# A change to a kernel

A Trainium2 kernel in raw Bass. Each change is traced through the code before it is run; then its result is given, and at the end why.

## The inputs

From the reference program:

~~~python
kernel_name = 'mk_adj_resnorm_d2_adj_128_bf9c23'
~~~

The reference program's inputs, by name, type and shape:

~~~text
x: float32 [8192, 128]
adj: float32 [8192, 8192]
L0_gnn_kernel: float32 [128, 128]
L0_gnn_bias: float32 [128]
L0_gnn_beta: float32 [8192]
L1_gnn_edge_index: int32 [2, 100]
L1_gnn_L: float32 [2, 2]
L1_gnn_mass: float32 [8192]
L1_gnn_evals0: float32 [64]
L1_gnn_evals1: float32 [128]
L1_gnn_diffusion_time: float32 [2, 128]
~~~

## The kernel

This version passes the check below.

~~~python
from contextlib import ExitStack
import concourse.bass as bass
from concourse import mybir
F32 = mybir.dt.float32
F32R = mybir.dt.float32r
ALU = mybir.AluOpType
ACT = mybir.ActivationFunctionType
AX = mybir.AxisListType
P = 128
N = 8192
F = 128
W = 512
TILES = N // P
BLOCKS = N // W
SUB = W // P
CHUNK = SUB * W
HALF = CHUNK // 2
RAW = 8
SPLIT = 4
LEAD = 3
HELD = 2
EPS = 1e-5
LATER = RAW - HELD - LEAD
BODY = [("A", c) for c in range(HELD)]
for i in range(BLOCKS - LEAD - HELD):
    BODY += [("A", HELD + i), ("T", LEAD + i)] if HELD + i < BLOCKS - LATER else [("T", LEAD + i)]
BODY += [("A", c) for c in range(BLOCKS - LEAD, BLOCKS - LATER)]
BODY += [("T", t) for t in range(BLOCKS - HELD, BLOCKS)]
BODY += [("A", BLOCKS - 3), ("T", 0), ("A", BLOCKS - 2), ("A", BLOCKS - 1)] + [("T", t) for t in range(1, LEAD)]
LAST_BODY = [("A", c) for c in range(HELD)]
for i in range(BLOCKS - LEAD - HELD):
    LAST_BODY += [None if i < LEAD else ("A", HELD + i - LEAD), ("T", LEAD + i)]
LAST_BODY += [("T", t) for t in range(BLOCKS - HELD, BLOCKS)]
LAST_BODY += [("A", c) for c in range(BLOCKS - (RAW - HELD), BLOCKS)]
assert BODY.index(("T", BLOCKS - HELD)) == LAST_BODY.index(("T", BLOCKS - HELD)) and len(LAST_BODY) == len(BODY)
L = len(BODY)
assert L == 2 * BLOCKS and BODY.index(("T", BLOCKS - HELD)) + RAW == L and L % RAW == 0
GAP_HEAD = RAW - HELD - LEAD
HEAD = BLOCKS + GAP_HEAD + LEAD
PASSES = BLOCKS - 2
LAST = HEAD + PASSES * L
TAIL = LAST + L
FINAL = TAIL + BLOCKS
ITEMS = [("T", t) for t in range(BLOCKS)] + [None] * GAP_HEAD + [("T", t) for t in range(LEAD)]
ITEMS += BODY * PASSES + LAST_BODY
ITEMS += [("A", c) for c in range(BLOCKS)] + [("Z", g) for g in range(BLOCKS * BLOCKS)]
def is_loaded(n):
    return ITEMS[n] is not None and not (ITEMS[n][0] == "A" and ITEMS[n][1] < HELD)
def is_turned(item):
    return item[0] == "T" and item[1] >= BLOCKS - HELD
LOADS = [sum(is_loaded(n) for n in range(at % RAW, at + 1, RAW)) for at in range(len(ITEMS))]
def running(marks):
    counts, count = [], 0
    for mark in marks:
        count += bool(mark)
        counts.append(count)
    return counts
STEPS = running(item is not None and item[0] == "T" and not is_turned(item) for item in ITEMS)
GPSIMD_LOW = {("A", c) for c in (1, 14, 15)}
BY_GPSIMD = [h == 1 and n < TAIL and ITEMS[n] in GPSIMD_LOW for n in range(len(ITEMS)) for h in range(2)]
LOW_GPSIMD = running(BY_GPSIMD)
LOW_VECTOR = running(ITEMS[u // 2] is not None and not BY_GPSIMD[u] for u in range(len(BY_GPSIMD)))
def missing_after(n):
    count = 0
    while n + 1 + count < len(ITEMS) and ITEMS[n + 1 + count] is None:
        count += 1
    return count
def build(nc, adj_t, adj_n, x_tiles, x_blocks, beta_mass, gnn_kernel, bias, evals0, evals1, times, x1_store, out):
    with ExitStack() as ctx:
        def sb(name, shape, dt=F32):
            return ctx.enter_context(nc.sbuf_tensor(name, shape, dt))
        def pb(name, shape):
            return ctx.enter_context(nc.psum_tensor(name, shape, F32))
        def sem(name):
            return ctx.enter_context(nc.semaphore(name))
        raw = sb("raw", [P, RAW, CHUNK])
        hi = sb("hi", [P, SPLIT, HALF], F32R)
        lo = sb("lo", [P, SPLIT, HALF], F32R)
        w_hi = sb("w_hi", [P, TILES * F], F32R)
        w_lo = sb("w_lo", [P, TILES * F], F32R)
        spec = sb("spec", [P, N])
        y_hi = sb("y_hi", [P, W], F32R)
        y_lo = sb("y_lo", [P, W], F32R)
        xi = sb("xi", [P, W])
        work = sb("work", [P, W])
        rows = sb("rows", [P, 2 * W])
        held_sums = sb("held_sums", [P, SUB, HELD])
        unused = sb("unused", [P, W], mybir.dt.bfloat16)
        k_sb = sb("k_sb", [P, F])
        bias_sb = sb("bias_sb", [P, F])
        ident = sb("ident", [P, P])
        ones = sb("ones", [P, 1])
        t_sb = sb("t_sb", [P, 2])
        bm = sb("bm", [P, 2 * SUB])
        e0 = xi[:, 0:TILES]
        e1 = xi[:, TILES:TILES + P]
        deg = sb("deg", [P, SUB])
        deg_held = sb("deg_held", [P, SUB])
        inv = sb("inv", [P, SUB])
        stats = sb("stats", [P, SUB, 6])
        mean = sb("mean", [P, SUB])
        gap = sb("gap", [P, SUB])
        var = sb("var", [P, SUB])
        root = sb("root", [P, SUB])
        quot = sb("quot", [P, SUB])
        rstd = sb("rstd", [P, SUB])
        shift = sb("shift", [P, SUB])
        res_t = spec[:, 0:2 * W].rearrange("p (b w) -> p b w", b=2)
        x1_in = spec[:, 2 * W:4 * W].rearrange("p (b w) -> p b w", b=2)
        fin = spec[:, 4 * W:6 * W].rearrange("p (b w) -> p b w", b=2)
        acc = pb("acc", [P, W])
        part = pb("part", [P, 2, W])
        turned = pb("turned", [P, 4, W])
        kout = pb("kout", [P, W])
        degp = turned[:, 3, 0:SUB]
        acc_end = [acc, kout]
        s_raw = [sem(f"s_raw{i}") for i in range(RAW)]
        s_hi = sem("s_hi")
        s_lo = sem("s_lo")
        s_lo_pool = sem("s_lo_pool")
        s_half = sem("s_half")
        s_rows = sem("s_rows")
        s_x = [sem(f"s_quarter{i}") for i in range(4)]
        s_whi = sem("s_whi")
        s_wlo = sem("s_wlo")
        s_zero = sem("s_zero")
        s_deg = sem("s_deg")
        s_share = sem("s_share")
        s_held = sem("s_held")
        s_xb = sem("s_xb")
        s_turn = sem("s_turn")
        s_evals = sem("s_evals")
        s_const = sem("s_const")
        s_ones = sem("s_ones")
        s_ident = sem("s_ident")
        s_negt = sem("s_negt")
        s_exp = sem("s_exp")
        s_xi = sem("s_xi")
        s_diag = sem("s_diag")
        s_agg = sem("s_agg")
        s_aggc = sem("s_aggc")
        s_kout = sem("s_kout")
        s_dve = sem("s_dve")
        s_var = sem("s_var")
        s_root = sem("s_root")
        s_y = sem("s_y")
        s_x1 = sem("s_x1")
        s_added = sem("s_added")
        s_norm = sem("s_norm")
        s_xn = sem("s_xn")
        s_yhi = sem("s_yhi")
        s_coef = sem("s_coef")
        s_zt = sem("s_zt")
        s_zhi = sem("s_zhi")
        s_zlo = sem("s_zlo")
        s_res = sem("s_res")
        s_rt = sem("s_rt")
        s_x1in = [sem("s_x1in0"), sem("s_x1in1")]
        s_sum = sem("s_sum")
        s_fin = sem("s_fin")
        s_out = sem("s_out")
        CONSTS = 3
        CHAIN = 11
        CHAIN_END = 8
        FEATURES_AT = BODY.index(("T", 0)) - 1
        CHAIN_AT = L - 4, L - 3, L - 2
        BIAS_AT = FEATURES_AT
        TURN_AT, SUM_AT, ROOT_AT, OUT_AT = 3, 6, 8, 11
        Z_TURN, Z_SPLIT = 11, 14
        out_blocks = out.rearrange("(b k p) f -> b p k f", k=SUB, p=P)
        block = ctx.enter_context(nc.Block())
        def landed(eng, q, m):
            per_pass = 0 if isinstance(m, int) else LOADS[q + L] - LOADS[q]
            eng.wait_ge(s_raw[q % RAW], m * (16 * per_pass) + 16 * LOADS[q])
        def halves(q, m, h):
            return m * (2 * L) + 2 * q + h + 1
        def turns(q, m, h):
            count = sum(item is not None and is_turned(item) for item in ITEMS[:q])
            return m * (2 * HELD) + 2 * count + h + 1
        def wait_low(eng, q, m, h):
            u = 2 * q + h
            done, counts = (s_lo_pool, LOW_GPSIMD) if BY_GPSIMD[u] else (s_lo, LOW_VECTOR)
            per_pass = 0 if isinstance(m, int) else counts[u + 2 * L] - counts[u]
            eng.wait_ge(done, m * per_pass + counts[u])
        def step_for(q, h):
            return 1 + (2 * missing_after(q) if h else 0)
        @block.sync
        def _(sp):
            def load(src, index, q, m):
                in_loop = not isinstance(m, int)
                before = (q + L if in_loop else q) - RAW
                while before >= 0 and ITEMS[before] is None:
                    before -= RAW
                if before >= 0:
                    u = 2 * before + 1
                    if ITEMS[before][0] == "T":
                        done, count, per_pass = s_rows, 2 * STEPS[before], 2 * (BLOCKS - HELD)
                    elif BY_GPSIMD[u]:
                        done, count, per_pass = s_lo_pool, LOW_GPSIMD[u], len(GPSIMD_LOW)
                    elif before < TAIL:
                        done, count, per_pass = s_lo, LOW_VECTOR[u], 2 * L - len(GPSIMD_LOW)
                    else:
                        done, count, per_pass = s_lo, LOW_VECTOR[u], 2 * L
                    sp.wait_ge(done, m * per_pass + count - per_pass if in_loop else count)
                sp.dma_start(raw[:, q % RAW, :], src[bass.ds(index, 1), :, :].rearrange("a p n -> p (a n)"))\
                  .then_inc(s_raw[q % RAW], 16)
            def load_step(t, block_at, q, m):
                if t < BLOCKS - HELD:
                    load(adj_t, block_at + t + HELD, q, m)
                else:
                    load(adj_n, block_at + t + HELD - BLOCKS, q, m)
            for n in range(HEAD):
                if n < 4:
                    quarter = slice(n * N // 4, (n + 1) * N // 4)
                    sp.dma_start(spec[:, quarter], x_tiles[:, quarter]).then_inc(s_x[n], 16)
                if ITEMS[n] is not None:
                    load_step(ITEMS[n][1], BLOCKS * (n >= BLOCKS), n, 0)
            def one_pass(order, q0, m, block_at):
                for q, item in enumerate(order):
                    if item is None:
                        continue
                    kind, t = item
                    if kind == "A":
                        if t >= HELD:
                            load(adj_n, block_at + t, q0 + q, m)
                    else:
                        load_step(t, block_at + (BLOCKS if t >= LEAD else 2 * BLOCKS), q0 + q, m)
            one_pass(BODY, HEAD, 0, 0)
            with sp.Fori(1, PASSES) as m:
                one_pass(BODY, HEAD, m, m * BLOCKS)
            one_pass(LAST_BODY, LAST, 0, PASSES * BLOCKS)
            for c in range(HELD, BLOCKS):
                load(adj_n, (BLOCKS - 1) * BLOCKS + c, TAIL + c, 0)
            def final(q0, m, first):
                for g in range(BLOCKS):
                    load(adj_t, m * (2 * BLOCKS) + first + g, q0 + g, m)
            final(FINAL, 0, 0)
            with sp.Fori(0, (BLOCKS - 2) // 2) as m:
                final(FINAL + BLOCKS, m, BLOCKS)
                final(FINAL + 2 * BLOCKS, m, 2 * BLOCKS)
            final(FINAL + (BLOCKS - 1) * BLOCKS, 0, (BLOCKS - 1) * BLOCKS)
            sp.wait_ge(s_out, 16 * BLOCKS)
            sp.wait_ge(s_x1, 16 * BLOCKS)
        @block.gpsimd
        def _(pool):
            nc.gpsimd.memset(ones[:, :], 1.0).then_inc(s_ones, 1)
            nc.gpsimd.memset(ident[:, :], 0.0).then_inc(s_ident, 1)
            pool.wait_ge(s_ident, 1)
            nc.gpsimd.affine_select(out=ident[:, :], in_=ident[:, :], compare_op=ALU.not_equal, fill=1.0,
                                    base=0, pattern=[[-1, P]], channel_multiplier=1).then_inc(s_ident, 1)
            def add_rows(t, q, m, s):
                landed(pool, q, m)
                before = m * (2 * (BLOCKS - HELD)) + 2 * (STEPS[q] - 1)
                head = isinstance(m, int) and m + s == 0
                first, second = raw[:, q % RAW, 0:HALF], raw[:, q % RAW, HALF:CHUNK]
                if t == 0:
                    if not head:
                        pool.wait_ge(s_deg, m + s)
                    wait_low(pool, q, m, 1)
                    nc.gpsimd.tensor_tensor(rows[:, :], first, second, ALU.add).then_inc(s_rows, 2)
                    return
                pool.wait_ge(s_rows, before)
                nc.gpsimd.tensor_tensor(rows[:, :], rows[:, :], first, ALU.add).then_inc(s_rows, 1)
                pool.wait_ge(s_rows, before + 1)
                wait_low(pool, q, m, 1)
                if head:
                    pool.wait_ge(s_share, t)
                    nc.gpsimd.tensor_tensor(rows[:, 0:W], rows[:, 0:W], second[:, 0:W], ALU.add).then_inc(s_rows, 1)
                else:
                    nc.gpsimd.tensor_tensor(rows[:, :], rows[:, :], second, ALU.add).then_inc(s_rows, 1)
            def low(q, m):
                pool.wait_ge(s_hi, halves(q, m, 1))
                wait_low(pool, q, m, 0)
                u = 2 * q + 1
                nc.gpsimd.tensor_tensor(lo[:, u % SPLIT, :], raw[:, q % RAW, HALF:CHUNK],
                                        hi[:, u % SPLIT, :].bitcast(F32), ALU.subtract).then_inc(s_lo_pool, 1)
            def add_bias(m, s):
                pool.wait_ge(s_agg, m + s + 1)
                nc.gpsimd.tensor_tensor(xi[:, :].rearrange("p (k f) -> p k f", f=F),
                                        xi[:, :].rearrange("p (k f) -> p k f", f=F),
                                        bias_sb[:, :].unsqueeze(1).to_broadcast([P, SUB, F]), ALU.add).then_inc(s_xb, 1)
            pool.wait_ge(s_const, 16 * CONSTS)
            for n in range(HEAD):
                if ITEMS[n] is not None and not is_turned(ITEMS[n]):
                    add_rows(ITEMS[n][1], n, 0, n // BLOCKS)
                if n == BLOCKS:
                    add_bias(0, 0)
            def one_pass(order, q0, m, s):
                for q, item in enumerate(order):
                    if item is not None and item[0] == "T" and not is_turned(item):
                        t = item[1]
                        add_rows(t, q0 + q, m, s + (0 if t >= LEAD else 1))
                    if item in GPSIMD_LOW:
                        low(q0 + q, m)
                    if q == BIAS_AT:
                        add_bias(m, s)
            with pool.Fori(0, PASSES) as m:
                one_pass(BODY, HEAD, m, 1)
            one_pass(LAST_BODY, LAST, 0, BLOCKS - 1)
            pool.wait_ge(s_exp, 2)
            pool.wait_ge(s_y, BLOCKS)
            for c in range(BLOCKS):
                if c:
                    pool.wait_ge(s_coef, 2 * c)
                nc.gpsimd.tensor_tensor(rows[:, 0:W].rearrange("p (k f) -> p k f", f=P),
                                        e1.unsqueeze(1).to_broadcast([P, SUB, P]),
                                        e0[:, c * SUB:(c + 1) * SUB].unsqueeze(2).to_broadcast([P, SUB, P]),
                                        ALU.mult).then_inc(s_coef, 1)
                pool.wait_ge(s_coef, 2 * c + 1)
                pool.wait_ge(s_added, (BLOCKS - 1) * BLOCKS + c + 2)
                nc.gpsimd.tensor_tensor(spec[:, c * W:(c + 1) * W], rows[:, 0:W], spec[:, c * W:(c + 1) * W],
                                        ALU.mult).then_inc(s_coef, 1)
        @block.scalar
        def _(act):
            act.dma_start(k_sb[:, :], gnn_kernel).then_inc(s_const, 16)
            act.dma_start(bias_sb[:, :], bias.partition_broadcast(P)).then_inc(s_const, 16)
            act.dma_start(t_sb[:, :], times).then_inc(s_const, 16)
            def split(q, m, item, between=None):
                turn = is_turned(item)
                if not turn:
                    landed(act, q, m)
                for h in range(2):
                    if not (isinstance(m, int) and 2 * q + h < SPLIT):
                        act.wait_ge(s_half, halves(q, m, h) - SPLIT)
                    if turn:
                        act.wait_ge(s_turn, turns(q, m, h))
                        src = turned[:, 2 * h:2 * h + 2, :].rearrange("p a w -> p (a w)")
                    else:
                        src = raw[:, q % RAW, h * HALF:(h + 1) * HALF]
                    nc.scalar.activation(hi[:, (2 * q + h) % SPLIT, :], src, ACT.Copy).then_inc(s_hi, step_for(q, h))
                    if h == 0 and between is not None:
                        between()
                    if sums:
                        held_row_sum(m, *sums.pop(0))
                if turn:
                    sums.extend((q, item[1] - BLOCKS + HELD, k) for k in range(SUB))
                    held_row_sum(m, *sums.pop(0))
            sums = []
            def held_row_sum(m, q, i, k):
                before = SUB * sum(item is not None and is_turned(item) for item in ITEMS[:q]) + k
                if before > 0:
                    act.wait_ge(s_held, m * (SUB * HELD) + before)
                nc.scalar.activation(unused[:, :], raw[:, q % RAW, k * W:(k + 1) * W], ACT.Copy,
                                     accum_out=held_sums[:, k, i:i + 1]).then_inc(s_held, 1)
            def load_block(m, s):
                if not (isinstance(m, int) and s + m == 0):
                    act.wait_ge(s_y, m + s)
                act.dma_start(xi[:, :], x_blocks[bass.ds(m + s, 1), :, :].rearrange("a p n -> p (a n)"))\
                   .then_inc(s_xi, 16)
                act.dma_start(bm[:, :], beta_mass[bass.ds(m + s, 1), :, :].rearrange("a p n -> p (a n)"))\
                   .then_inc(s_xi, 16)
            def diag(m, s):
                act.wait_ge(s_xi, m * 32 + 32 * (s + 1))
                if not (isinstance(m, int) and s + m == 0):
                    act.wait_ge(s_x1, m * 16 + 16 * s)
                for k in range(SUB):
                    nc.scalar.activation(work[:, k * P:(k + 1) * P], ident[:, :], ACT.Copy,
                                         scale=bm[:, k:k + 1]).then_inc(s_diag, 1)
            def copy_agg(m, s, bank):
                act.wait_ge(s_agg, m + s + 1)
                nc.scalar.activation(work[:, :], bank, ACT.Copy).then_inc(s_aggc, 1)
            def take_root(m, nth):
                act.wait_ge(s_var, m + nth + 1)
                nc.scalar.activation(root[:, :], var[:, :], ACT.Sqrt).then_inc(s_root, 1)
            def normalise(m, s):
                act.wait_ge(s_norm, m + s + 1)
                for k in range(SUB):
                    cols = slice(k * F, (k + 1) * F)
                    nc.scalar.activation(work[:, cols], work[:, cols], ACT.Identity, scale=rstd[:, k:k + 1],
                                         bias=shift[:, k:k + 1]).then_inc(s_xn, 1)
            def mass_high(m, s, last_a):
                act.wait_ge(s_xn, m * SUB + SUB * (s + 1))
                if last_a is not None:
                    act.wait_ge(s_half, last_a)
                for k in range(SUB):
                    cols = slice(k * F, (k + 1) * F)
                    nc.scalar.activation(y_hi[:, cols], work[:, cols], ACT.Copy, scale=bm[:, SUB + k:SUB + k + 1])\
                      .then_inc(s_yhi, 1)
            def store_x1(m, s):
                act.wait_ge(s_y, m + s + 1)
                act.dma_start(x1_store[bass.ds(m + s, 1), :, :].rearrange("a p n -> p (a n)"), work[:, :])\
                   .then_inc(s_x1, 16)
            load_block(0, 0)
            for n in range(HEAD):
                if n < 4:
                    quarter = slice(n * N // 4, (n + 1) * N // 4)
                    act.wait_ge(s_x[n], 16)
                    nc.scalar.activation(w_hi[:, quarter], spec[:, quarter], ACT.Copy).then_inc(s_whi, 1)
                if ITEMS[n] is not None:
                    split(n, 0, ITEMS[n])
                if 7 <= n < 7 + N // HALF:
                    if n == 7:
                        act.wait_ge(s_wlo, 4)
                    here = spec[:, (n - 7) * HALF:(n - 6) * HALF]
                    nc.scalar.activation(here, here, ACT.Copy, scale=0.0)\
                      .then_inc(s_zero if n < 6 + N // HALF else s_added, 1)
                if n == 4:
                    act.wait_ge(s_ident, 2)
                    diag(0, 0)
                if n == HEAD - 2:
                    copy_agg(0, 0, part[:, 0, :])
            while sums:
                held_row_sum(0, *sums.pop(0))
            take_root(0, 0)
            normalise(0, 0)
            mass_high(0, 0, None)
            def one_pass(order, q0, m, s):
                for q, item in enumerate(order):
                    between = None
                    if q == L - 1 and item == BODY[-1]:
                        between = lambda: mass_high(m, s + 1, halves(q0 + BODY.index(("A", BLOCKS - 1)), m, 1))
                    if item is not None:
                        split(q0 + q, m, item, between)
                    if q == 4:
                        store_x1(m, s)
                        load_block(m, s + 1)
                    if q == 10:
                        diag(m, s + 1)
                    if q == FEATURES_AT + 1:
                        copy_agg(m, s + 1, acc[:, :])
                    if q == L - 3:
                        take_root(m, s + 1)
                    if q == L - 2:
                        normalise(m, s + 1)
                if order is LAST_BODY:
                    mass_high(m, s + 1, halves(q0 + L - 1, m, 1))
                assert not sums
            with act.Fori(0, PASSES) as m:
                one_pass(BODY, HEAD, m, 0)
            one_pass(LAST_BODY, LAST, 0, PASSES)
            def split_z(c):
                act.wait_ge(s_zt, c + 1)
                nc.scalar.activation(w_hi[:, c * W:(c + 1) * W], turned[:, c % 4, :], ACT.Copy).then_inc(s_zhi, 1)
            for e in range(2 * BLOCKS):
                split(TAIL + e, 0, ITEMS[TAIL + e])
                if e == 0:
                    store_x1(0, BLOCKS - 1)
                    act.dma_start(e0, evals0.partition_broadcast(P)).then_inc(s_evals, 16)
                    act.dma_start(e1, evals1.partition_broadcast(P)).then_inc(s_evals, 16)
                if e == 1:
                    act.wait_ge(s_negt, 1)
                    act.wait_ge(s_evals, 32)
                    nc.scalar.activation(e0, e0, ACT.Exp, scale=t_sb[:, 0:1]).then_inc(s_exp, 1)
                    nc.scalar.activation(e1, e1, ACT.Exp, scale=t_sb[:, 1:2]).then_inc(s_exp, 1)
                if 0 <= e - Z_SPLIT < BLOCKS:
                    split_z(e - Z_SPLIT)
            def finish(g, m, j, b):
                if g == 0:
                    if j == 0:
                        act.wait_ge(s_zt, BLOCKS)
                        act.wait_ge(s_x1, 16 * BLOCKS)
                    act.dma_start(x1_in[:, b, :], x1_store[bass.ds(m * 2 + j, 1), :, :]
                                  .rearrange("a p n -> p (a n)")).then_inc(s_x1in[b], 16)
                if g == 1:
                    act.wait_ge(s_half, halves(FINAL + (j + 1) * BLOCKS - 1, m, 1))
                    nc.scalar.activation(res_t[:, b, :], acc_end[b][:, :], ACT.Copy).then_inc(s_res, 1)
                if g == ROOT_AT:
                    take_root(m * 2, BLOCKS + j)
                if g == OUT_AT:
                    act.wait_ge(s_fin, m * 2 + j + 1)
                    act.dma_start(out_blocks[bass.ds(m * 2 + j, 1), :, :, :].rearrange("a p k f -> (a p) k f"),
                                  fin[:, b, :].rearrange("p (k f) -> p k f", f=F)).then_inc(s_out, 16)
                if g == BLOCKS - 1:
                    act.wait_ge(s_out, m * 32 + 16 * (j + 1))
            def final(q0, m, j, b):
                for g in range(BLOCKS):
                    split(q0 + g, m, ("Z", g))
                    finish(g, m, j, b)
            with act.Fori(0, (BLOCKS - 2) // 2) as m:
                final(FINAL + BLOCKS, m, 0, 0)
                final(FINAL + 2 * BLOCKS, m, 1, 1)
            final(FINAL + (BLOCKS - 1) * BLOCKS, 0, BLOCKS - 2, 0)
            for g in range(BLOCKS):
                finish(g, 0, BLOCKS - 1, 1)
        @block.vector
        def _(dve):
            chain = [0]
            def link(ins, base):
                chain[0] += 1
                ins.then_inc(s_dve, 1)
                dve.wait_ge(s_dve, base + chain[0])
            def split(q, m, item, between=None):
                for h in range(2):
                    if h == 1 and between is not None:
                        between()
                    if BY_GPSIMD[2 * q + h]:
                        continue
                    dve.wait_ge(s_hi, halves(q, m, h))
                    if is_turned(item):
                        src = turned[:, 2 * h:2 * h + 2, :].rearrange("p a w -> p (a w)")
                    else:
                        src = raw[:, q % RAW, h * HALF:(h + 1) * HALF]
                    nc.vector.tensor_tensor(lo[:, (2 * q + h) % SPLIT, :], src,
                                            hi[:, (2 * q + h) % SPLIT, :].bitcast(F32), ALU.subtract)\
                      .then_inc(s_lo, 1)
            def add_part(m, s, c, q):
                dve.wait_ge(s_half, halves(q, m, 1))
                if True:
                    dve.wait_ge(s_added, m * BLOCKS + s * BLOCKS + c + 1)
                here = spec[:, (c % BLOCKS) * W:(c % BLOCKS + 1) * W]
                nc.vector.tensor_tensor(here, part[:, c % 2, :], here, ALU.add).then_inc(s_added, 1)
            def statistics(src, base):
                for k in range(SUB):
                    ins = nc.vector.bn_stats(stats[:, k, :], src[:, k * F:(k + 1) * F])
                link(ins, base)
                nc.vector.tensor_tensor(mean[:, :], stats[:, :, 1], stats[:, :, 4], ALU.add)
                nc.vector.tensor_tensor(gap[:, :], stats[:, :, 1], stats[:, :, 4], ALU.subtract)
                link(nc.vector.tensor_tensor(var[:, :], stats[:, :, 2], stats[:, :, 5], ALU.add), base)
                nc.vector.tensor_scalar(mean[:, :], mean[:, :], 0.5, None, ALU.mult)
                nc.vector.tensor_scalar(var[:, :], var[:, :], 1.0 / F, EPS, ALU.mult, ALU.add)
                link(nc.vector.scalar_tensor_tensor(out=quot[:, :], in0=gap[:, :], scalar=0.25, in1=gap[:, :],
                                                    op0=ALU.mult, op1=ALU.mult), base)
                nc.vector.tensor_tensor(var[:, :], var[:, :], quot[:, :], ALU.add).then_inc(s_var, 1)
            def reciprocal_root(m, nth, base):
                dve.wait_ge(s_root, m + nth + 1)
                link(nc.vector.reciprocal(rstd[:, :], root[:, :]), base)
                link(nc.vector.scalar_tensor_tensor(out=quot[:, :], in0=var[:, :], scalar=0.5, in1=rstd[:, :],
                                                    op0=ALU.mult, op1=ALU.mult), base)
                link(nc.vector.scalar_tensor_tensor(out=quot[:, :], in0=root[:, :], scalar=0.5, in1=quot[:, :],
                                                    op0=ALU.mult, op1=ALU.add), base)
                link(nc.vector.reciprocal(rstd[:, :], quot[:, :]), base)
            def centre(dst, src, k):
                return nc.vector.tensor_scalar(dst[:, k * F:(k + 1) * F], src[:, k * F:(k + 1) * F],
                                               mean[:, k:k + 1], rstd[:, k:k + 1], ALU.subtract, ALU.mult)
            def layer0(m, s):
                chain[0] = 0
                base = m * CHAIN + s * CHAIN
                dve.wait_ge(s_deg, m + s + 1)
                dve.wait_ge(s_xi, m * 32 + 32 * (s + 1))
                dve.wait_ge(s_held, m * (SUB * HELD) + SUB * HELD * (s + 1))
                nc.vector.tensor_reduce(deg_held[:, :], held_sums[:, :, :], AX.X, ALU.add)
                link(nc.vector.tensor_tensor(deg[:, :], degp, bm[:, 0:SUB], ALU.add), base)
                link(nc.vector.tensor_tensor(deg[:, :], deg[:, :], deg_held[:, :], ALU.add), base)
                link(nc.vector.reciprocal(inv[:, :], deg[:, :]), base)
            def layer0_sum(m, s):
                base = m * CHAIN + s * CHAIN
                dve.wait_ge(s_kout, m + s + 1)
                dve.wait_ge(s_xb, m + s + 1)
                for k in range(SUB):
                    cols = slice(k * F, (k + 1) * F)
                    ins = nc.vector.scalar_tensor_tensor(out=work[:, cols], in0=kout[:, cols], scalar=inv[:, k:k + 1],
                                                         in1=xi[:, cols], op0=ALU.mult, op1=ALU.add)
                link(ins, base)
                statistics(work, base)
            def layer0_normalise(m, s):
                base = m * CHAIN + s * CHAIN
                reciprocal_root(m, s, base)
                nc.vector.scalar_tensor_tensor(out=shift[:, :], in0=mean[:, :], scalar=-1.0, in1=rstd[:, :],
                                               op0=ALU.mult, op1=ALU.mult).then_inc(s_norm, 1)
            def layer0_mass(m, s):
                dve.wait_ge(s_yhi, m * SUB + SUB * (s + 1))
                for k in range(SUB):
                    cols = slice(k * F, (k + 1) * F)
                    ins = nc.vector.scalar_tensor_tensor(out=y_lo[:, cols], in0=work[:, cols],
                                                         scalar=bm[:, SUB + k:SUB + k + 1],
                                                         in1=y_hi[:, cols].bitcast(F32),
                                                         op0=ALU.mult, op1=ALU.subtract)
                ins.then_inc(s_y, 1)
                assert chain[0] == CHAIN
            LAYER0 = [layer0, layer0_sum, layer0_normalise, layer0_mass]
            dve.wait_ge(s_const, 16 * CONSTS)
            nc.vector.tensor_scalar(t_sb[:, :], t_sb[:, :], -1.0, None, ALU.mult).then_inc(s_negt, 1)
            for n in range(HEAD):
                if n < 4:
                    quarter = slice(n * N // 4, (n + 1) * N // 4)
                    dve.wait_ge(s_whi, n + 1)
                    nc.vector.tensor_tensor(w_lo[:, quarter], spec[:, quarter], w_hi[:, quarter].bitcast(F32),
                                            ALU.subtract).then_inc(s_wlo, 1)
                if ITEMS[n] is not None:
                    split(n, 0, ITEMS[n])
                if 1 <= n < BLOCKS - HELD:
                    tile = raw[:, n % RAW, (SUB - 1) * W:SUB * W]
                    if n == 1:
                        nc.vector.tensor_copy(kout[:, :], tile).then_inc(s_share, 1)
                    else:
                        dve.wait_ge(s_share, n - 1)
                        nc.vector.tensor_tensor(kout[:, :], kout[:, :], tile, ALU.add).then_inc(s_share, 1)
                if n == BLOCKS - 1:
                    dve.wait_ge(s_rows, 2 * (BLOCKS - HELD))
                    dve.wait_ge(s_share, BLOCKS - HELD - 1)
                    nc.vector.tensor_tensor(rows[:, W:2 * W], rows[:, W:2 * W], kout[:, :], ALU.add)\
                      .then_inc(s_share, 1)
            for part_of in LAYER0:
                part_of(0, 0)
            dve.wait_ge(s_zero, N // HALF - 1)
            def one_pass(order, q0, m, s):
                for q, item in enumerate(order):
                    if q in CHAIN_AT:
                        LAYER0[CHAIN_AT.index(q)](m, s + 1)
                    between = None
                    if q == L - 1 and item == BODY[-1]:
                        between = lambda: layer0_mass(m, s + 1)
                    last = order[q - 2] if q >= 2 else None
                    add = last is not None and last[0] == "A"
                    if add and item is not None and item[0] == "A":
                        between = lambda: add_part(m, s, last[1], q0 + q - 2)
                    if item is not None:
                        split(q0 + q, m, item, between)
                    if add and not (item is not None and item[0] == "A"):
                        add_part(m, s, last[1], q0 + q - 2)
                for q in range(len(order) - 2, len(order)):
                    if order[q][0] == "A":
                        add_part(m, s, order[q][1], q0 + q)
                if order is LAST_BODY:
                    layer0_mass(m, s + 1)
            with dve.Fori(0, PASSES) as m:
                one_pass(BODY, HEAD, m, 0)
            one_pass(LAST_BODY, LAST, 0, PASSES)
            for e in range(2 * BLOCKS):
                if 0 <= e - 2 < BLOCKS:
                    split(TAIL + e, 0, ITEMS[TAIL + e], lambda: add_part(0, BLOCKS - 1, e - 2, TAIL + e - 2))
                else:
                    split(TAIL + e, 0, ITEMS[TAIL + e])
                if 0 <= e - Z_SPLIT < BLOCKS:
                    c = e - Z_SPLIT
                    dve.wait_ge(s_zhi, c + 1)
                    nc.vector.tensor_tensor(w_lo[:, c * W:(c + 1) * W], turned[:, c % 4, :],
                                            w_hi[:, c * W:(c + 1) * W].bitcast(F32), ALU.subtract).then_inc(s_zlo, 1)
            def finish(g, m, j, b):
                base = BLOCKS * CHAIN + m * (2 * CHAIN_END) + j * CHAIN_END
                if g == SUM_AT:
                    chain[0] = 0
                    dve.wait_ge(s_rt, m * 2 + j + 1)
                    dve.wait_ge(s_x1in[b], m * 16 + 16 * (j // 2 + 1))
                    link(nc.vector.tensor_tensor(x1_in[:, b, :], turned[:, 2 + b, :], x1_in[:, b, :], ALU.add), base)
                    statistics(x1_in[:, b, :], base)
                if g == ROOT_AT:
                    reciprocal_root(m * 2, BLOCKS + j, base)
                    for k in range(SUB):
                        ins = centre(fin[:, b, :], x1_in[:, b, :], k)
                    ins.then_inc(s_fin, 1)
                    assert chain[0] == CHAIN_END
            def final(q0, m, j, b):
                for g in range(BLOCKS):
                    split(q0 + g, m, ("Z", g))
                    finish(g, m, j, b)
            with dve.Fori(0, (BLOCKS - 2) // 2) as m:
                final(FINAL + BLOCKS, m, 0, 0)
                final(FINAL + 2 * BLOCKS, m, 1, 1)
            final(FINAL + (BLOCKS - 1) * BLOCKS, 0, BLOCKS - 2, 0)
            for g in range(BLOCKS):
                finish(g, 0, BLOCKS - 1, 1)
        @block.tensor
        def _(pe):
            def multiply(dst, left_hi, left_lo, first_tile, q, m, start, stop, ahead=None, between=None):
                for h in range(2):
                    at = (2 * q + h) % SPLIT
                    pe.wait_ge(s_hi, halves(q, m, h))
                    for k in range(2):
                        cols = slice((first_tile + 2 * h + k) * P, (first_tile + 2 * h + k + 1) * P)
                        moving = hi[:, at, k * W:(k + 1) * W]
                        nc.tensor.matmul(dst, left_hi[:, cols], moving, start=(start and h == 0 and k == 0), stop=False)
                        nc.tensor.matmul(dst, left_lo[:, cols], moving, start=False, stop=False)
                    wait_low(pe, q, m, h)
                    for k in range(2):
                        cols = slice((first_tile + 2 * h + k) * P, (first_tile + 2 * h + k + 1) * P)
                        ins = nc.tensor.matmul(dst, left_hi[:, cols], lo[:, at, k * W:(k + 1) * W],
                                               start=False, stop=(stop and h == 1 and k == 1))
                    ins.then_inc(s_half, step_for(q, h))
                    if ahead is not None and is_turned(ahead):
                        turn_half(ahead, q + 2, m, h)
                    if between is not None and h == 0:
                        between()
            def turn_half(item, q, m, h):
                landed(pe, q, m)
                if item[1] > BLOCKS - HELD:
                    wait_low(pe, q - 1, m, h)
                for k in range(2):
                    for b in range(SUB):
                        at = b * W + (2 * h + k) * P
                        turn = nc.tensor.transpose(turned[:, 2 * h + k, b * P:(b + 1) * P],
                                                   raw[:, q % RAW, at:at + P], ident[:, :])
                turn.then_inc(s_turn, 1)
            def first_product(t, q, m, s, bank, ahead=None):
                if t == 0 and not (isinstance(m, int) and m + s < 2):
                    pe.wait_ge(s_aggc, m + s)
                multiply(bank, w_hi, w_lo, SUB * ((t + HELD) % BLOCKS), q, m, t == 0, False, ahead)
                if t == BLOCKS - 1:
                    pe.wait_ge(s_diag, m * SUB + SUB * (s + 1))
                    for k in range(SUB):
                        cols = slice(k * P, (k + 1) * P)
                        ins = nc.tensor.matmul(bank[:, cols], xi[:, cols], work[:, cols],
                                               start=False, stop=(k == SUB - 1))
                    ins.then_inc(s_agg, 1)
                    degree_product(m, s)
            def degree_product(m, s):
                pe.wait_ge(s_rows, m * (2 * (BLOCKS - HELD)) + 2 * (BLOCKS - HELD) * (s + 1))
                if isinstance(m, int) and m + s == 0:
                    pe.wait_ge(s_share, BLOCKS - HELD)
                for k in range(SUB):
                    for a in range(2):
                        ins = nc.tensor.matmul(turned[:, 3, k:k + 1], rows[:, a * W + k * P:a * W + (k + 1) * P],
                                               ones[:, :], start=(a == 0), stop=(a == 1))
                ins.then_inc(s_deg, 1)
            def feature_product(m, s):
                pe.wait_ge(s_aggc, m + s + 1)
                for k in range(SUB):
                    cols = slice(k * P, (k + 1) * P)
                    ins = nc.tensor.matmul(kout[:, k * F:(k + 1) * F], work[:, cols], k_sb[:, :], start=True, stop=True)
                ins.then_inc(s_kout, 1)
            def second_product(c, q, m, s, ahead=None, between=None):
                if c == 0:
                    pe.wait_ge(s_y, m + s + 1)
                if c >= 1:
                    pe.wait_ge(s_added, m * BLOCKS + s * BLOCKS + c)
                multiply(part[:, c % 2, :], y_hi, y_lo, 0, q, m, True, True, ahead, between)
            pe.wait_ge(s_const, 16 * CONSTS)
            pe.wait_ge(s_ones, 1)
            pe.wait_ge(s_ident, 2)
            for n in range(HEAD):
                if ITEMS[n] is None:
                    continue
                t = ITEMS[n][1]
                if n < BLOCKS:
                    pe.wait_ge(s_wlo, max(u + HELD for u in range(n + 1) if u < BLOCKS - HELD) // 4 + 1)
                    first_product(t, n, 0, 0, part[:, 0, :], ITEMS[n + 2] if n + 2 < BLOCKS else None)
                else:
                    first_product(t, n, 0, 1, acc[:, :])
                    if t == 0:
                        feature_product(0, 0)
            def one_pass(order, q0, m, s):
                for q, item in enumerate(order):
                    kind, t = item or (None, None)
                    ahead = order[q + 2] if q + 2 < len(order) else None
                    if item is None:
                        pass
                    elif kind == "A":
                        between = (lambda: feature_product(m, s + 1)) if q == FEATURES_AT else None
                        second_product(t, q0 + q, m, s, ahead, between)
                    elif t >= LEAD:
                        first_product(t, q0 + q, m, s + 1, acc[:, :], ahead)
                    else:
                        first_product(t, q0 + q, m, s + 2, acc[:, :], ahead)
            with pe.Fori(0, PASSES) as m:
                one_pass(BODY, HEAD, m, 0)
            one_pass(LAST_BODY, LAST, 0, PASSES)
            for e in range(2 * BLOCKS):
                if e < BLOCKS:
                    second_product(e, TAIL + e, 0, BLOCKS - 1)
                else:
                    pe.wait_ge(s_zlo, e - BLOCKS + 1)
                    multiply(acc[:, :], w_hi, w_lo, SUB * (e - BLOCKS), TAIL + e, 0,
                             e == BLOCKS, e == 2 * BLOCKS - 1)
                c = e - Z_TURN
                if 0 <= c < BLOCKS:
                    pe.wait_ge(s_coef, 2 * (c + 1))
                    if c >= 4:
                        pe.wait_ge(s_zlo, c - 3)
                    for k in range(SUB):
                        at = c * W + k * P
                        turn = nc.tensor.transpose(turned[:, c % 4, k * P:(k + 1) * P], spec[:, at:at + P], ident[:, :])
                    turn.then_inc(s_zt, 1)
            def finish(g, m, j, b):
                if g == TURN_AT:
                    pe.wait_ge(s_res, m * 2 + j + 1)
                    for k in range(SUB):
                        cols = slice(k * P, (k + 1) * P)
                        turn = nc.tensor.transpose(turned[:, 2 + b, cols], res_t[:, b, cols], ident[:, :])
                    turn.then_inc(s_rt, 1)
            def final(q0, m, j, b):
                for g in range(BLOCKS):
                    multiply(acc_end[1 - b][:, :], w_hi, w_lo, SUB * g, q0 + g, m, g == 0, g == BLOCKS - 1)
                    finish(g, m, j, b)
            with pe.Fori(0, (BLOCKS - 2) // 2) as m:
                final(FINAL + BLOCKS, m, 0, 0)
                final(FINAL + 2 * BLOCKS, m, 1, 1)
            final(FINAL + (BLOCKS - 1) * BLOCKS, 0, BLOCKS - 2, 0)
            finish(TURN_AT, 0, BLOCKS - 1, 1)
def kernel(**inputs):
    import numpy as np
    import concourse.bacc as bacc
    from concourse.bass_utils import run_bass_kernel_spmd
    adj = np.asarray(inputs["adj"])
    x = np.asarray(inputs["x"])
    beta_mass = np.stack([np.asarray(inputs["L0_gnn_beta"]), np.asarray(inputs["L1_gnn_mass"])])
    arrays = {
        "adj_t": adj.reshape(BLOCKS, W, BLOCKS, SUB, P).transpose(0, 2, 4, 3, 1).reshape(-1, P, CHUNK),
        "adj_n": adj.reshape(BLOCKS, SUB, P, BLOCKS, W).transpose(0, 3, 2, 1, 4).reshape(-1, P, CHUNK),
        "x_tiles": x.reshape(TILES, P, F).transpose(1, 0, 2).reshape(P, TILES * F),
        "x_blocks": x.reshape(BLOCKS, SUB, P, F).transpose(0, 2, 1, 3).reshape(BLOCKS, P, SUB * F),
        "beta_mass": beta_mass.reshape(2, BLOCKS, SUB, P).transpose(1, 3, 0, 2).reshape(BLOCKS, P, 2 * SUB),
        "gnn_kernel": np.asarray(inputs["L0_gnn_kernel"]),
        "bias": np.asarray(inputs["L0_gnn_bias"]),
        "evals0": np.asarray(inputs["L1_gnn_evals0"]),
        "evals1": np.asarray(inputs["L1_gnn_evals1"]),
        "times": np.asarray(inputs["L1_gnn_diffusion_time"]).T,
    }
    arrays = {name: np.ascontiguousarray(a) for name, a in arrays.items()}
    nc = bacc.Bacc("TRN2", target_bir_lowering=False, num_devices=1)
    args = [nc.dram_tensor(name, a.shape, F32, kind="ExternalInput").ap() for name, a in arrays.items()]
    args.append(nc.dram_tensor("x1_store", (BLOCKS, P, SUB * F), F32).ap())
    args.append(nc.dram_tensor("out", (N, F), F32, kind="ExternalOutput").ap())
    build(nc, *args)
    result = run_bass_kernel_spmd(nc, [arrays], core_ids=[0])
    return result.results[0]["out"]
~~~

## The check

Each version is built for the chip and then run in the instruction-level simulator with its race detector on. The run must end, and the outputs must be finite and agree with the reference within bounds. A version can fail by a data race, a semaphore race, a deadlock, NaN or inf, wrong values, a read of memory that it has not written, or a refusal by the build. The simulator fills memory that was never written with NaN and refuses most reads of bytes that still belong to an earlier tile. The race detector takes semaphore waits and drains, with what follows from them, as order. Queue order serves between TensorE's matmuls and transposes, except in the row-tile case below; on another engine it does not order a compute instruction's write after an earlier compute instruction's read, whatever the distance. It also counts as data races, when nothing orders them, two engines on one PSUM bank and 32-partition quadrant, reads included; two matmuls from different row tiles of one tiling mode into one bank and quadrant; and two Pool instructions in which different Q7 cores both read or both write the same 16 partitions, the cores being counted from each operand's start partition. A wait on an engine's compute instruction covers its earlier compute instructions. Most reads of SBUF or PSUM bytes last written under another tensor's name are refused, padding included.

## Change 1, to the kernel above

~~~diff
--- before.py
+++ after.py
@@ -20,16 +20,16 @@
 LEAD = 3
 HELD = 2
 EPS = 1e-5
-LATER = RAW - HELD - LEAD
 BODY = [("A", c) for c in range(HELD)]
 for i in range(BLOCKS - LEAD - HELD):
-    BODY += [("A", HELD + i), ("T", LEAD + i)] if HELD + i < BLOCKS - LATER else [("T", LEAD + i)]
-BODY += [("A", c) for c in range(BLOCKS - LEAD, BLOCKS - LATER)]
+    BODY += [("A", HELD + i), ("T", LEAD + i)]
 BODY += [("T", t) for t in range(BLOCKS - HELD, BLOCKS)]
 BODY += [("A", BLOCKS - 3), ("T", 0), ("A", BLOCKS - 2), ("A", BLOCKS - 1)] + [("T", t) for t in range(1, LEAD)]
+LEFT_OUT = 3, 6, 9
 LAST_BODY = [("A", c) for c in range(HELD)]
 for i in range(BLOCKS - LEAD - HELD):
-    LAST_BODY += [None if i < LEAD else ("A", HELD + i - LEAD), ("T", LEAD + i)]
+    a = ("A", HELD + i - sum(at < i for at in LEFT_OUT))
+    LAST_BODY += [None if i in LEFT_OUT else a, ("T", LEAD + i)]
 LAST_BODY += [("T", t) for t in range(BLOCKS - HELD, BLOCKS)]
 LAST_BODY += [("A", c) for c in range(BLOCKS - (RAW - HELD), BLOCKS)]
 assert BODY.index(("T", BLOCKS - HELD)) == LAST_BODY.index(("T", BLOCKS - HELD)) and len(LAST_BODY) == len(BODY)
@@ -57,7 +57,7 @@
     return counts
 STEPS = running(item is not None and item[0] == "T" and not is_turned(item) for item in ITEMS)
 GPSIMD_LOW = {("A", c) for c in (1, 14, 15)}
-BY_GPSIMD = [h == 1 and n < TAIL and ITEMS[n] in GPSIMD_LOW for n in range(len(ITEMS)) for h in range(2)]
+BY_GPSIMD = [h == 1 and n < LAST and ITEMS[n] in GPSIMD_LOW for n in range(len(ITEMS)) for h in range(2)]
 LOW_GPSIMD = running(BY_GPSIMD)
 LOW_VECTOR = running(ITEMS[u // 2] is not None and not BY_GPSIMD[u] for u in range(len(BY_GPSIMD)))
 def missing_after(n):
@@ -156,7 +156,6 @@
         s_res = sem("s_res")
         s_rt = sem("s_rt")
         s_x1in = [sem("s_x1in0"), sem("s_x1in1")]
-        s_sum = sem("s_sum")
         s_fin = sem("s_fin")
         s_out = sem("s_out")
         CONSTS = 3
@@ -164,7 +163,6 @@
         CHAIN_END = 8
         FEATURES_AT = BODY.index(("T", 0)) - 1
         CHAIN_AT = L - 4, L - 3, L - 2
-        BIAS_AT = FEATURES_AT
         TURN_AT, SUM_AT, ROOT_AT, OUT_AT = 3, 6, 8, 11
         Z_TURN, Z_SPLIT = 11, 14
         out_blocks = out.rearrange("(b k p) f -> b p k f", k=SUB, p=P)
@@ -197,7 +195,7 @@
                         done, count, per_pass = s_rows, 2 * STEPS[before], 2 * (BLOCKS - HELD)
                     elif BY_GPSIMD[u]:
                         done, count, per_pass = s_lo_pool, LOW_GPSIMD[u], len(GPSIMD_LOW)
-                    elif before < TAIL:
+                    elif before < LAST:
                         done, count, per_pass = s_lo, LOW_VECTOR[u], 2 * L - len(GPSIMD_LOW)
                     else:
                         done, count, per_pass = s_lo, LOW_VECTOR[u], 2 * L
@@ -290,9 +288,9 @@
                     if item is not None and item[0] == "T" and not is_turned(item):
                         t = item[1]
                         add_rows(t, q0 + q, m, s + (0 if t >= LEAD else 1))
-                    if item in GPSIMD_LOW:
+                    if BY_GPSIMD[2 * (q0 + q) + 1]:
                         low(q0 + q, m)
-                    if q == BIAS_AT:
+                    if q == FEATURES_AT:
                         add_bias(m, s)
             with pool.Fori(0, PASSES) as m:
                 one_pass(BODY, HEAD, m, 1)
@@ -495,8 +493,7 @@
                       .then_inc(s_lo, 1)
             def add_part(m, s, c, q):
                 dve.wait_ge(s_half, halves(q, m, 1))
-                if True:
-                    dve.wait_ge(s_added, m * BLOCKS + s * BLOCKS + c + 1)
+                dve.wait_ge(s_added, m * BLOCKS + s * BLOCKS + c + 1)
                 here = spec[:, (c % BLOCKS) * W:(c % BLOCKS + 1) * W]
                 nc.vector.tensor_tensor(here, part[:, c % 2, :], here, ALU.add).then_inc(s_added, 1)
             def statistics(src, base):
@@ -522,7 +519,7 @@
             def centre(dst, src, k):
                 return nc.vector.tensor_scalar(dst[:, k * F:(k + 1) * F], src[:, k * F:(k + 1) * F],
                                                mean[:, k:k + 1], rstd[:, k:k + 1], ALU.subtract, ALU.mult)
-            def layer0(m, s):
+            def layer0_degree(m, s):
                 chain[0] = 0
                 base = m * CHAIN + s * CHAIN
                 dve.wait_ge(s_deg, m + s + 1)
@@ -542,12 +539,12 @@
                                                          in1=xi[:, cols], op0=ALU.mult, op1=ALU.add)
                 link(ins, base)
                 statistics(work, base)
-            def layer0_normalise(m, s):
+            def layer0_scales(m, s):
                 base = m * CHAIN + s * CHAIN
                 reciprocal_root(m, s, base)
                 nc.vector.scalar_tensor_tensor(out=shift[:, :], in0=mean[:, :], scalar=-1.0, in1=rstd[:, :],
                                                op0=ALU.mult, op1=ALU.mult).then_inc(s_norm, 1)
-            def layer0_mass(m, s):
+            def layer0_mass_low(m, s):
                 dve.wait_ge(s_yhi, m * SUB + SUB * (s + 1))
                 for k in range(SUB):
                     cols = slice(k * F, (k + 1) * F)
@@ -557,7 +554,7 @@
                                                          op0=ALU.mult, op1=ALU.subtract)
                 ins.then_inc(s_y, 1)
                 assert chain[0] == CHAIN
-            LAYER0 = [layer0, layer0_sum, layer0_normalise, layer0_mass]
+            LAYER0 = [layer0_degree, layer0_sum, layer0_scales, layer0_mass_low]
             dve.wait_ge(s_const, 16 * CONSTS)
             nc.vector.tensor_scalar(t_sb[:, :], t_sb[:, :], -1.0, None, ALU.mult).then_inc(s_negt, 1)
             for n in range(HEAD):
@@ -589,7 +586,7 @@
                         LAYER0[CHAIN_AT.index(q)](m, s + 1)
                     between = None
                     if q == L - 1 and item == BODY[-1]:
-                        between = lambda: layer0_mass(m, s + 1)
+                        between = lambda: layer0_mass_low(m, s + 1)
                     last = order[q - 2] if q >= 2 else None
                     add = last is not None and last[0] == "A"
                     if add and item is not None and item[0] == "A":
@@ -602,7 +599,7 @@
                     if order[q][0] == "A":
                         add_part(m, s, order[q][1], q0 + q)
                 if order is LAST_BODY:
-                    layer0_mass(m, s + 1)
+                    layer0_mass_low(m, s + 1)
             with dve.Fori(0, PASSES) as m:
                 one_pass(BODY, HEAD, m, 0)
             one_pass(LAST_BODY, LAST, 0, PASSES)
~~~

### Trace

1. Hunks in diff order.
   - `LATER` goes and `BODY` is generated without its conditional. `LEFT_OUT = 3, 6, 9` moves the three `None` entries of `LAST_BODY`. This touches counts taken from `ITEMS`: `LOADS`, `LOW_*`, `missing_after`.
   - `BY_GPSIMD` is cut at `n < LAST` instead of `n < TAIL`. Touches `lo`, `s_lo`, `s_lo_pool`.
   - `s_sum` and `BIAS_AT` are removed.
   - The SP `load` chooses the vector per-pass count by `before < LAST`.
   - Pool calls `low` by `BY_GPSIMD[2 * (q0 + q) + 1]` and adds the bias at `FEATURES_AT`.
   - `if True:` is dropped. The `layer0` functions are renamed in their definitions, in `LAYER0` and in two calls in `one_pass`.

2. Is `BODY` the same list? Old `LATER` = 8-2-3 = 3, and the test is `HELD + i < 13` for i up to 10, so 12 < 13 always holds. The extra range was `range(13, 13)`, which is empty. `BODY` is identical: T14 at 24, T15 at 25, A13 at 26, T0 at 27, A14 at 28, A15 at 29, T1 at 30, T2 at 31. `LATER` has no other use. `FEATURES_AT` stays 26.

3. New `LAST_BODY`:
   - 0 A0, 1 A1, 2 A2, 3 T3, 4 A3, 5 T4, 6 A4, 7 T5, 8 None, 9 T6.
   - 10 A5, 11 T7, 12 A6, 13 T8, 14 None, 15 T9.
   - 16 A7, 17 T10, 18 A8, 19 T11, 20 None, 21 T12, 22 A9, 23 T13.
   - 24 T14, 25 T15, 26..31 A10..A15.
   
   Each A occurs once and in order. Length is 32 and T14 is at 24, so the assertions hold. HEAD = 22, LAST = 470, TAIL = 502.

4. Do `s_hi` and `s_half` stay aligned over the gaps? `step_for(q, 1)` gives 1 + 2·1 at q = 7, 13 and 19. Relative to LAST, T5's second half lifts the count from 15 to 18, which is `halves(8, 1)`. Item 9 then waits for 19 on `s_hi`. ACT's slot wait for item 9, h=0 is `s_half` >= 19-4 = 15, the half u=14. Slot 18%4 = 2 equals 14%4, so the wait covers the right reader. Item 10, h=0 (u=20, slot 0) waits for 17, met at 18, after u=12, the slot's last real user. PE uses the same `step_for`. In the loops, HEAD+31 is followed by A0, so no wrong step is baked in. The gaps close.

5. Does a load overwrite a raw slot still in use? `while before >= 0 and ITEMS[before] is None: before -= RAW`.
   - Load at LAST+16 (slot 6): LAST+8 is None, so `before` = LAST+0, the held A0. It waits for `s_lo` at `LOW_VECTOR[941]`, which is A0's second half. DVE's read there follows ACT's `s_hi`, and ACT's row sums of that slot precede it on ACT.
   - Load at LAST+22 goes back to A4 at 6; load at LAST+28 goes back to A6 at 12. Both are vector halves.
   - T predecessors use `s_rows`, and `add_rows` itself waits on the low half.
   
   `LOADS` skips None and A0/A1 exactly as `one_pass` does, so `landed` counts the DMAs issued. One slot's next DMA starts only after the previous contents were consumed, so its semaphore is not shared by two DMAs in flight. This respects the Trainium skill's DMA page, which warns that two in-flight DMAs on one semaphore can satisfy a wait early.

6. Does `add_part` still run once per A, in order? DVE looks at `order[q - 2]`. A0 is added at q=2, A1 at 3, A2 at 4, A3 at 6. At q=8 the item is None and last is A4: `split` is skipped, and `add and not (...)` still adds A4. At 10 last is None. Then A5 at 12, A6 at 14, A7 at 18, A8 at 20, A9 at 24, A10..A13 at 28..31, and A14, A15 after the loop. The `s_added` waits c+1 are met in sequence.

7. Can PE starve on `s_added`? PE's A(c) needs the add of c-2. A5 at 10 needs A3, added at DVE 6. A6 at 12 needs A4, added at 8. A9 at 22 needs A7, added at 18. A11 at 27 needs A9, added at DVE 24 after T14's low halves. Those need `s_turn`, which PE posts inside item 22. No cycle. A12 at 28 needs A10, added between the halves of DVE 28; the first half needs only ACT's high half, which waits on `s_half` of item 26.

8. The moved low halves. BY_GPSIMD is now false for 471, 500 and 501. DVE's `continue` no longer skips them, Pool's new condition does not issue them, and `wait_low` on PE selects `s_lo` with `LOW_VECTOR`. Each half has exactly one writer. In the loop, `BY_GPSIMD[2*(22+q)+1]` is true at q = 1, 28 and 29, the old set. For None entries it is false. Loop counts are 3 and 61 per pass, unaffected by the cut, since LAST is past the HEAD+2L samples.

9. Is DVE's write of `lo` slot 3 at LAST+1, h=1 ordered after Pool's earlier write and PE's reads? DVE waits `s_hi`; ACT waited `s_half` minus SPLIT; PE had waited for the low half whoever wrote it. The chain is semaphores throughout. The operands (SBUF fp32, output F32R) are the form DVE already takes at other halves. The result is the same subtraction.

10. Possible cycle at the end of the last pass, now that DVE carries A14 and A15 h=1. DVE 28 waits `s_deg` (PE 25) and `s_held`: sums drain 3, 5→4, 2, 0 over items 24..27. DVE 29 waits `s_kout`: PE's feature product inside 26 waits ACT's `copy_agg` after split 27, whose slots need `s_half` only of item 25. DVE 30 waits `s_root`: ACT takes it after split 29, needing PE 27. DVE 30 h=1 waits `s_hi` of (30,1), which needs PE 28. ACT normalises after split 30 on `s_norm`, posted before DVE's split 30. DVE 31 adds A13 after PE 29, then h=1. PE 31 then finishes, ACT's `mass_high` waits `halves(q0 + L - 1, m, 1)`, DVE adds A14 and A15, then takes `s_yhi`. It ends.

11. TAIL loads: TAIL+6 and TAIL+7 follow A14 and A15. `BY_GPSIMD[u]` is false, so `s_lo` with `LOW_VECTOR[u]` is used; without a loop only `count` matters. The `before < LAST` split matters only in loops: the body loop has `before` up to HEAD+55, per pass 61; the final loop has 64, matching 32 items of two vector halves.

12. Pool's later work on `rows` after the last pass waits `s_y` >= 16, which follows `s_deg` through DVE, so dropping its two last `low` calls removes no needed order. ACT's actions at q=4 and q=10 now sit after A3 and A5 instead of None and T entries; `store_x1`, `load_block` and `diag` keep their own waits (`s_y`, `s_xi`, `s_x1`). PE's `ahead` at 22 and 23 still finds T14 and T15.

13. Names: `s_sum` was only defined. `BIAS_AT` equalled `FEATURES_AT`. The removed `if True:` leaves the wait in place. All uses of the renamed functions are renamed.

14. Weighing: no fault remains. The riskiest new access is DVE's low half of A1, A14 and A15 in the last pass. It is closed by `dve.wait_ge(s_hi, halves(q, m, h))` with ACT's `s_half` wait, and by `wait_low` taking its choice from the same `BY_GPSIMD`. The moved gaps are closed by `step_for` and the `before` walk. The forecast is a pass.

Verdict before the run: it passes the check (chance of passing: 95 in 100).

### Result

The version passed the check.

## Why change 1 passed

A near version deadlocked:

~~~text
DeadlockException: Deadlock detected!
simulate(): machine quiescent with 43 timeline(s) still parked — deadlock:
  core 0 I-1343: parked on SemWait { wait: SyncWait { sync_type: semaphore, id: 133, ant_name: Some("s_agg"), wait_mode: sem_ge_imm, wait_value: Some(16), wait_reg: None }, receive_overhead_ns: 35 }
  core 0 I-2104: parked on SemWait { wait: SyncWait { sync_type: semaphore, id: 124, ant_name: Some("s_turn"), wait_mode: sem_ge_imm, wait_value: Some(61), wait_reg: None }, receive_overhead_ns: 8 }
[cut]
~~~

From that version to this one (the hunks that bear on the fault; 11 others are left out):

~~~diff
--- before.py
+++ after.py
@@ -21,15 +21,14 @@
 HELD = 2
 EPS = 1e-5
-LATER = RAW - HELD - LEAD
 BODY = [("A", c) for c in range(HELD)]
 for i in range(BLOCKS - LEAD - HELD):
-    BODY += [("A", HELD + i), ("T", LEAD + i)] if HELD + i < BLOCKS - LATER else [("T", LEAD + i)]
-BODY += [("A", c) for c in range(BLOCKS - LEAD, BLOCKS - LATER)]
+    BODY += [("A", HELD + i), ("T", LEAD + i)]
 BODY += [("T", t) for t in range(BLOCKS - HELD, BLOCKS)]
 BODY += [("A", BLOCKS - 3), ("T", 0), ("A", BLOCKS - 2), ("A", BLOCKS - 1)] + [("T", t) for t in range(1, LEAD)]
+LEFT_OUT = 3, 6, 9
 LAST_BODY = [("A", c) for c in range(HELD)]
-LEFT_OUT = 8,9,10
 for i in range(BLOCKS - LEAD - HELD):
-    LAST_BODY += [None if i in LEFT_OUT else ("A", len(LAST_BODY) - i - sum(at < i for at in LEFT_OUT)), ("T", LEAD + i)]
+    a = ("A", HELD + i - sum(at < i for at in LEFT_OUT))
+    LAST_BODY += [None if i in LEFT_OUT else a, ("T", LEAD + i)]
 LAST_BODY += [("T", t) for t in range(BLOCKS - HELD, BLOCKS)]
 LAST_BODY += [("A", c) for c in range(BLOCKS - (RAW - HELD), BLOCKS)]
~~~

The place most easily broken is the work that PE hangs on a list entry. Transposes for a held tile are issued only inside `multiply`, through `turn_half(ahead, q + 2, m, h)`. For `None`, PE runs `pass`, so `ahead` is dropped. T14 and T15 stand at 24 and 25, so entries 22 and 23 must be real.

With `LEFT_OUT = 3, 6, 9` the gaps are at 8, 14 and 20. Entry 22 is A9 and entry 23 is T13, and both turns are issued.

The near version's `LEFT_OUT = 8,9,10` puts gaps at 18, 20 and 22. Its index expression gives the same value, since `len(LAST_BODY) - i` is 2 + i. T14's turn is never issued. The message shows a wait for `s_turn` 61: 30 turned items precede (2 in the head, 28 in 14 passes), and 2·30 + 0 + 1 = 61 is T14's first half in the last pass. ACT posts no high half, and DVE no low half. PE, likely inside entry 23, waits for that low half before turning T15. T15's product never runs, so `s_agg` never reaches 16, the other parked wait, likely Pool's `add_bias`.

The rule comes from the code. The other differing hunks do not explain the message.

On a chip. No chip run of this version is shown, and a pass in the simulator leaves that open.

The trace in hindsight. The forecast was right. Step 12 decided it with "PE's `ahead` at 22 and 23 still finds T14 and T15", helped by step 7's "which PE posts inside item 22". Neither says that a `None` at 22 would drop the turn, the exact fault of the near version.

Step 12 is false in "instead of None and T entries": in the old `LAST_BODY` entry 4 was `None`, but entry 10 was A3 (i = 4, 2 + 4 - 3). The `diag` call thus already followed an A, and the conclusion stands.

The other numbers recount correctly. The pass settles, for the simulator, the doubts on `step_for`, the `before` walk and the vector low halves of A1, A14 and A15. No step rests on left-out lines.

To carry over. When a change moves empty entries in a schedule list, check what other work is attached to each emptied position, such as look-ahead transposes issued two entries early, as well as the counts and buffer reuse.
